# A change to a kernel

A Trainium2 kernel in raw Bass. Each change is traced through the code before it is run; then its result is given, and at the end why.

## The inputs

From the reference program:

~~~python
kernel_name = 'mk_xattn_ffn_d1_seqx_r8_339f2f'
~~~

The reference program's inputs, by name, type and shape:

~~~text
x: float32 [16, 56, 256]
ctx_2048: float32 [16, 1500, 256]
L0_xattn_q_w: float32 [256, 2048]
L0_xattn_q_b: float32 [2048]
L0_xattn_k_w: float32 [256, 2048]
L0_xattn_k_b: float32 [2048]
L0_xattn_v_w: float32 [256, 2048]
L0_xattn_v_b: float32 [2048]
L0_xattn_ki_w: float32 [256, 2048]
L0_xattn_ki_b: float32 [2048]
L0_xattn_vi_w: float32 [256, 2048]
L0_xattn_vi_b: float32 [2048]
L0_xattn_o_w: float32 [2048, 256]
L0_xattn_o_b: float32 [256]
L0_xattn_nq_s: float32 [2048]
L0_xattn_nkt_s: float32 [2048]
L0_xattn_nki_s: float32 [2048]
L0_ffn_router_w: float32 [32, 256]
L0_ffn_expert_bias: float32 [32]
L0_ffn_gate_w: float32 [32, 128, 256]
L0_ffn_up_w: float32 [32, 128, 256]
L0_ffn_down_w: float32 [32, 256, 128]
L0_ffn_shared_gate_w: float32 [128, 256]
L0_ffn_shared_up_w: float32 [128, 256]
L0_ffn_shared_down_w: float32 [256, 128]
~~~

## The kernel

This version passes the check below. Parts that the changes do not touch are left out, as marked.

~~~python
import concourse.bass as bass
from concourse import mybir
from contextlib import ExitStack
F32 = mybir.dt.float32
F32R = mybir.dt.float32r
ACT = mybir.ActivationFunctionType
ALU = mybir.AluOpType
ds = bass.ds
P = 128
B, S, DIM = 16, 56, 256
NC = DIM // P
N = B * S
H, D = 16, 128
INNER = H * D
N_IMG, L = 257, 1500
GB = 4
NG = B // GB
GN = GB * S
HS = H * S
HALF = HS // 2
IMG_TILES = -(-N_IMG // P)
TXT_TILES = -(-(L - N_IMG) // P)
# ... lines 23 to 30 stand in the diff
E, K_TOP, I = 32, 4, 128
ALPHA = 7.0
SMALL = {"qb": 0, "nq": 16, "kb": 32, "nk": 64, "vb": 96, "ob": 128, "end": 130}
# ... lines 34 to 40 stand in the diff
    return t % ring if t < TILES - 1 else ring
def rank_slot(t):
    s = int(t >= IMG_TILES)
# ... lines 44 to 49 stand in the diff
    if t >= ring:
        return 0, t - ring
    return 1, max(k for k in range(TILES - 1) if k % ring == t)
def layer_norm(nc, ctx, tag, xT, keep, banks):
    sem = lambda n: ctx.enter_context(nc.semaphore(f"{tag}_{n}"))
    sums, centred, squared, var, var_eps, rstd, rstd_wide, done = [
        sem(n) for n in ("sums", "centred", "squared", "var", "var_eps", "rstd", "rstd_wide", "done")]
# ... lines 57 to 60 left out
    def tensor(pe, ones, ident, meanwhile=(lambda: None, lambda: None)):
        for half in range(2):
# ... lines 63 to 82 left out
    def vector(dve, meanwhile=(lambda: None, lambda: None)):
# ... lines 84 to 97 left out
        for c in range(NC):
            nc.vector.tensor_tensor(keep(c), keep(c), wide, ALU.mult).then_inc(done, 1)
# ... lines 100 to 103 left out
def build(nc, xT_in, ctx_in, qw_in, kw_in, kwb_in, vw_in, small_in, router_in, bias_in, ffn_in, out):
    ctx = ExitStack()
    with ctx:
        def sb(name, shape, dt=F32, stack=ctx):
            return stack.enter_context(nc.sbuf_tensor(name, shape, dt))
        def sem(name, stack=ctx):
            return stack.enter_context(nc.semaphore(name))
        probs_dram = nc.dram_tensor("probs_by_expert", [E + 1, N], F32, kind="Internal").ap()
        psum = ctx.enter_context(nc.psum_tensor("psum", [P, 8, 512], F32))
        xT = sb("xT", [P, NC, N])
        ident = sb("ident", [P, P])
        ones = sb("ones", [P, P])
        minus_half = sb("minus_half", [P, 16])
        attn = ExitStack()
        with attn:
            small = sb("small", [P, SMALL["end"]], stack=attn)
            key_scale = sb("key_scale", [P, 2, H], stack=attn)
            bias_cols = sb("bias_cols", [P, H, 4], stack=attn)
            bias_high = sb("bias_high", [P, H, 4], F32R, attn)
            bias_low = sb("bias_low", [P, H, 4], F32R, attn)
            v_bias = sb("v_bias", [P, H], stack=attn)
            x_high = sb("x_high", [P, NC, N], F32R, attn)
            x_low = sb("x_low", [P, NC, N], F32R, attn)
            gram_high = sb("gram_high", [P, 2, NC, DIM], F32R, attn)
            gram_low = sb("gram_low", [P, 2, NC, DIM], F32R, attn)
            twice_wb = sb("twice_wb", [P, 2, DIM], stack=attn)
# ... lines 130 to 144 stand in the diff
        sem = lambda n: ctx.enter_context(nc.semaphore(n))
        KW = 4
        WB = DIM + 2
# ... lines 148 to 152 left out
        bb_ready, cols_ready, cols_wide = sem("bb_ready"), sem("cols_ready"), sem("cols_wide")
        GRAM = 3
# ... lines 155 to 160 stand in the diff
        gram_high_ready, gram_split = sem("gram_high_ready"), sem("gram_split")
        x_high_ready, x_split = sem("x_high_ready"), sem("x_split")
        ln_pe, ln_dve, ln_pool, ln_done = layer_norm(
# ... lines 164 to 177 left out
        @block.gpsimd
        def _(gp):
# ... lines 180 to 185 stand in the diff
            ln_pool(gp, minus_half)
        @block.tensor
        def _(pe):
            def gram(heads):
                for h in heads:
                    pe.wait_ge(kw_split, h + 1)
                    for s in range(2):
                        high, low = [x[:, h % 2, s * WB:(s + 1) * WB] for x in (kw_high, kw_low)]
                        for c in range(NC):
                            out, cols = psum[:, GRAM + s * NC + c, 0:WB], slice(c * P, (c + 1) * P)
# ... lines 196 to 209 left out
            nc.tensor.matmul(psum[:, 0, 0:2], ones[:, :], bb_cols[:, :], start=True, stop=True).then_inc(cols_wide, 1)
        @block.scalar
        def _(act):
            def split(heads):
                for h in heads:
                    act.wait_ge(kw_loaded[h % KW], 16 * (h // KW + 1))
                    if h >= 2:
                        act.wait_ge(kw_used, h - 1)
                    nc.scalar.activation(kw_high[:, h % 2, :], kw[:, h % KW, :], ACT.Copy).then_inc(kw_high_ready, 1)
# ... lines 219 to 222 left out
            for c in range(NC):
                act.wait_ge(ln_done, c + 1)
                nc.scalar.activation(x_high[:, c, :], xn[:, c, :], ACT.Copy).then_inc(x_high_ready, 1)
# ... lines 226 to 230 left out
        def _(dve):
            dve.wait_ge(const_ready, 1)
            nc.vector.tensor_copy(ones_r[:, :], ones[:, :])
            nc.vector.tensor_scalar(rank_w[:, :, :], ones[:, 0:1].to_broadcast([P, RANK_RING, P]), 0.0, None,
                                    ALU.mult).then_inc(scale_ready, 1)
            dve.wait_ge(scale_ready, 1)
            for s in range(2):
                for row in (32 * s, 64 + 32 * s):
                    nc.vector.tensor_copy(rank_w[row:row + 1, 2 * s:2 * s + 2, :],
                                          ones[row:row + 1, :].unsqueeze(1).to_broadcast([1, 2, P]))\
                        .then_inc(scale_ready, 1)
            dve.wait_ge(small_loaded, 16)
            for s in range(2):
                nc.vector.scalar_tensor_tensor(key_scale[:, s, :], nk[:, s, :], float(D) ** -0.5, nq, ALU.mult,
                                               ALU.mult).then_inc(scale_ready, 1)
            dve.wait_ge(scale_ready, 7)
            for s in range(2):
                for i in range(2):
                    nc.vector.tensor_tensor(bias_cols[:, :, s + 2 * i], kb[:, s, :], key_scale[:, s, :], ALU.mult)\
                        .then_inc(bias_ready, 1)
            nc.vector.tensor_tensor(v_bias[:, :], vb[:, 0, :], vb[:, 1, :], ALU.add).then_inc(scale_ready, 1)
            dve.wait_ge(bias_high_ready, 1)
            dve.wait_ge(bias_ready, 4)
            nc.vector.tensor_tensor(bias_low[:, :, :], bias_cols[:, :, :], bias_high[:, :, :].bitcast(F32),
                                    ALU.subtract).then_inc(bias_split, 1)
            for s in range(2):
# ... lines 257 to 269 stand in the diff
                nc.vector.tensor_tensor(x_low[:, c, :], xn[:, c, :], x_high[:, c, :].bitcast(F32), ALU.subtract)\
                    .then_inc(x_split, 1)
            split(range(9, H))
            dve.wait_ge(gram_high_ready, 1)
            nc.vector.tensor_copy(wb_cols[:, :], psum[:, GRAM:GRAM + 4, DIM]).then_inc(cols_ready, 1)
            nc.vector.tensor_tensor(gram_low[:, :, :, :].rearrange("p s c n -> p (s c) n"),
                                    psum[:, GRAM:GRAM + 4, 0:DIM],
                                    gram_high[:, :, :, :].bitcast(F32).rearrange("p s c n -> p (s c) n"),
                                    ALU.subtract).then_inc(gram_split, 1)
            dve.wait_ge(cols_wide, 1)
            nc.vector.tensor_scalar(twice_wb[:, :, :], psum[:, 1:3, 0:DIM], 2.0, None, ALU.mult).then_inc(gram_split, 1)
# ... lines 281 to 287 stand in the diff
        names = {}
        def sem(n):
            names[n] = ctx.enter_context(nc.semaphore(n))
            return names[n]
# ... lines 292 to 298 stand in the diff
        is_safe = sb("is_safe", [1, 1], mybir.dt.int32)
# ... lines 300 to 313 left out
        stage = sb("stage", [P, STAGE_RING + 1, 2 * DIM])
        q_square = stage[:, 2, 0:2 * GN].rearrange("p (a n) -> p a n", a=2)
        square_w_ring = stage[:, 3, 0:WRING * (1 + 2 * H)].rearrange("p (a n) -> p a n", a=WRING)
        c_high = sb("c_high", [P, CTX_RING + 1, 2 * DIM], F32R)
        c_low = sb("c_low", [P, CTX_RING + 1, 2 * DIM], F32R)
# ... lines 319 to 324 stand in the diff
        p_high = sb("p_high", [P, 2, HALF], F32R)
        p_low = sb("p_low", [P, 2, HALF], F32R)
        zeros = sb("zeros", [P, 1])
        p_sum = sb("p_sum", [P, 4, HALF])
        p_sum_high = sb("p_sum_high", [P, HALF], F32R)
        p_sum_low = sb("p_sum_low", [P, HALF], F32R)
        taken = lambda i, col, cols: shared[:, i, col:col + cols]
# ... lines 332 to 334 left out
        r_high, r_low = [[taken(i, 2 * WCOLS, RCOLS), taken(i, 2 * WCOLS + RCOLS, RCOLS), flat2(parts[:, :, :]),
                          taken(i, 2 * WCOLS + 2 * RCOLS, RCOLS)] for i, parts in enumerate((p_high, p_low))]
        ow_high, ow_low = [[taken(i, 2 * WCOLS + 3 * RCOLS, DIM), c[:, CTX_RING, 0:DIM], c[:, CTX_RING, DIM:2 * DIM],
                            sums[:, 0:DIM]] for i, (c, sums) in enumerate(((c_high, p_sum_high), (c_low, p_sum_low)))]
# ... lines 339 to 345 stand in the diff
        flat = q_raw[:, :, :].rearrange("p h n -> p (h n)")
# ... lines 347 to 351 left out
        inverse = p_low[:, 0, 0:2 * TILES].rearrange("p (t r) -> p t r", r=2)
        negative = p_low[:, 1, 0:2 * HS // P]
# ... lines 354 to 362 left out
        zeros_stored = sem("zeros_stored")
        ctx_high, ctx_low, ctx_twice, stage_used = sem("ctx_high"), sem("ctx_low"), sem("ctx_twice"), sem("stage_used")
        gram_done, norm_summed, key_norm = sem("gram_done"), sem("norm_summed"), sem("key_norm")
        u_high_ready, u_split = sem("u_high_ready"), sem("u_split")
        scores_done, exp_done, probs_split, av_done = (
            sem("scores_done"), sem("exp_done"), sem("probs_split"), sem("av_done"))
        sum_added, sum_high_ready, sum_split = sem("sum_added"), sem("sum_high_ready"), sem("sum_split")
        sum_wide, recip_ready, o_copied, o_scaled = sem("sum_wide"), sem("recip_ready"), sem("o_copied"), sem("o_scaled")
# ... lines 371 to 384 left out
        y_done, y_added = sem("y_done"), sem("y_added")
# ... lines 386 to 392 stand in the diff
            body(GB * g, 0, False, True)
# ... lines 394 to 424 left out
        def _(sp):
            def load_tile(it, t):
                back, k = before(t, STAGE_RING)
                sp.wait_ge(stage_used, TILES * (it - back) + k + 1 + CREDIT["stage_used"])
                sp.dma_start(stage[:, slot(t, STAGE_RING), :], ctx_in[ds(TILES * it + t, 1), :, :]
                             .rearrange("a p n -> p (a n)")).then_inc(ctx_loaded[slot(t, STAGE_RING)], 16)
# ... lines 431 to 436 left out
            def load_rank(it, t):
                i, (back, k) = rank_slot(t)
                sp.wait_ge(scores_done, UNITS * (it - back) + 2 * k + 2 + CREDIT["scores_done"])
# ... lines 440 to 442 left out
            def maxima(it, bl):
# ... lines 444 to 455 left out
                for s in range(2):
                    for row in (32 * s + 1, 32 * s + 2):
                        sp.dma_start(rank_rows[row:row + 1, ds(bl, 1), :].rearrange("p a n -> p (a n)").bitcast(F32),
                                     negative_dram[ds(it, 1), 7 * s:7 * s + 7, :].rearrange("a k n -> a (k n)"))\
                            .then_inc(max_stored, 16)
            def no_maxima():
# ... lines 462 to 476 stand in the diff
                    for t in range(TILES):
                        load_tile(*ahead(GB * g + j, t + PREP))
# ... lines 479 to 482 left out
        def _(pe):
            pe.sem_inc(scores_done, CREDIT["scores_done"])
            pe.sem_inc(av_done, CREDIT["av_done"])
# ... lines 486 to 495 left out
            def queries(g):
# ... lines 497 to 499 left out
                def products(h, i, nth, last):
                    pe.wait_ge(w_low_ready, w_index(g, 0, h) + 1 + CREDIT["w_low"])
                    pe.wait_ge(q_copied, H * g + h - 1 + CREDIT["q_copied"])
                    for c in range(NC):
                        cols = slice(c * P, (c + 1) * P)
# ... lines 505 to 531 left out
            def absorb(g):
                def products(h, i, nth, last):
# ... lines 534 to 539 left out
                    for s in range(2):
                        for c in range(NC):
                            cols = slice(s * DIM + c * P, s * DIM + (c + 1) * P)
# ... lines 543 to 558 left out
            def scores(it, bl, u):
                t, half = divmod(u, 2)
                s, k = int(t >= IMG_TILES), slot(t, CTX_RING)
                cols = slice(half * HALF, (half + 1) * HALF)
                if t in (0, IMG_TILES):
                    pe.wait_ge(u_split, 4 * it + 2 * s + half + 1)
# ... lines 565 to 569 left out
                pe.wait_ge(exp_done, UNITS * it + u - 1 + CREDIT["exp_done"])
                out = psum[:, SC + half, 0:HALF]
                for c in range(NC):
                    w = slice(c * P, (c + 1) * P)
                    three(out, c_high[:, k, w], c_low[:, k, w], u_high[:, 2 * s + c, cols], u_low[:, 2 * s + c, cols],
                          c == 0, False)
                nc.tensor.matmul(out, rank_w[:, rank_slot(t)[0], :], rank_rows[:, ds(bl, 1), cols].rearrange("p a n -> p (a n)"),
                                 start=False, stop=True).then_inc(scores_done, 1)
# ... lines 578 to 587 stand in the diff
                                 p_high[0:n, half, :], p_low[0:n, half, :], first, last_tile)
                last.then_inc(av_done, 1)
            def sums(it, s, half):
# ... lines 591 to 593 left out
                nc.tensor.matmul(psum[:, SUM, 0:HALF], ones_r[:, :], p_sum_high[:, :], start=True, stop=False)
                nc.tensor.matmul(psum[:, SUM, 0:HALF], ones_r[:, :], p_sum_low[:, :], start=False, stop=True)\
# ... lines 596 to 619 left out
            def outputs(g):
                def values(h, i, nth, last):
# ... lines 622 to 624 left out
                    for k in range(4):
                        cols, r = slice(k * P, (k + 1) * P), slice(k * GN, (k + 1) * GN)
# ... lines 627 to 629 left out
                def project(h, i, nth, last):
                    pe.wait_ge(v_split, H * g + h + 1 + CREDIT["v_split"])
                    for c in range(NC):
                        cols = slice(c * P, (c + 1) * P)
# ... lines 634 to 640 left out
            def maxima(it, bl):
                pe.wait_ge(max_u_split, it + 1)
                for t in range(TILES):
# ... lines 644 to 650 left out
                    for half in range(2):
                        cols = slice(half * HALF, (half + 1) * HALF)
# ... lines 653 to 670 left out
            pe.wait_ge(start_ready, START_STEPS)
            for t in range(PREP - 1):
                gram(0, t)
            with pe.Fori(0, NG) as g:
                pe.wait_ge(y_added, g + CREDIT["y_added"])
                queries(g)
                absorb(g)
                pe.wait_ge(u_copied, H * (g + 1) + CREDIT["u_copied"])
# ... lines 679 to 685 stand in the diff
            act.sem_inc(exp_done, CREDIT["exp_done"])
            act.sem_inc(q_copied, CREDIT["q_copied"])
            act.sem_inc(u_copied, CREDIT["u_copied"])
            act.sem_inc(v_copied, CREDIT["v_copied"])
            act.sem_inc(o_copied, CREDIT["o_copied"])
            def copy(out, in_, **kw):
                return nc.scalar.activation(out, in_, ACT.Copy, **kw)
            def loaded(g, phase, i, nth):
                act.wait_ge(w_loaded[i], 16 * (3 * (H // WRING) * g + (H // WRING) * phase + nth + 1))
            def queries(g):
# ... lines 696 to 705 left out
                copy(q_rms_wide[:, :], psum[:, 2, 0:GN]).then_inc(q_wide_copied, 1)
            def absorb(g):
                def ready(h, i, nth, last):
                    loaded(g, 1, i, nth)
                    act.wait_ge(w_used, 2 * H * g + H + h - WRING + 1 + CREDIT["w_used"])
                    for s in range(2):
                        cols = slice(s * DIM, (s + 1) * DIM)
# ... lines 713 to 715 left out
                    copy(r_high[i][:, 0:GN], q_hat[:, i, :]).then_inc(q_high_ready, 1)
# ... lines 717 to 724 left out
            def prepare(it, t):
                k, st = slot(t, CTX_RING), slot(t, STAGE_RING)
                per = len([x for x in range(TILES) if slot(x, STAGE_RING) == st])
                nth = len([x for x in range(t) if slot(x, STAGE_RING) == st])
                act.wait_ge(ctx_loaded[st], 16 * (per * it + nth + 1))
                act.wait_ge(av_done, last_unit_of_buffer(it, t))
                copy(c_high[:, k, :], stage[:, st, :]).then_inc(ctx_high, 1)
            def split_u(it, bl, s, half):
                last = UNITS * (it - 1) + (2 * IMG_TILES if s == 0 else UNITS)
                act.wait_ge(scores_done, last + CREDIT["scores_done"])
                cols = slice(half * HALF, (half + 1) * HALF)
                copy(u_high[:, 2 * s:2 * s + 2, cols], rows_uo[:, ds(4 * bl + 2 * s, 2), cols])\
                    .then_inc(u_high_ready, 1)
            def exponentials(it, u):
                t, half = divmod(u, 2)
# ... lines 740 to 763 stand in the diff
                        split_u(it, bl, 0, half)
                for step in range(UNITS):
# ... lines 766 to 769 left out
                    if step % 2 == 0:
# ... lines 771 to 778 stand in the diff
                for step in range(3):
                    carried(it, bl, step)
            def outputs(g):
                def ready(h, i, nth, last):
                    loaded(g, 2, i, nth)
                    act.wait_ge(v_done, H * g + h - WRING + 1 + CREDIT["v_done"])
                    copy(w_high[i], v_stage[:, i, 0:WCOLS]).then_inc(w_high_ready, 1)
                    act.wait_ge(o_scaled, 4 * GB * (g + 1) + CREDIT["o_scaled"])
                    uo = rows_uo[:, :, ds(h * S, S)].rearrange("p (b r) q -> p r b q", b=GB)
                    copy(r_high[i].rearrange("p (r b q) -> p r b q", r=4, b=GB), uo).then_inc(o_high_ready, 1)
                def take(h, i, nth, last):
                    act.wait_ge(v_done, H * g + h + 1 + CREDIT["v_done"])
                    act.wait_ge(v_split, H * g + h - WRING + 1 + CREDIT["v_split"])
                    nc.scalar.activation(v_out[:, i, :], psum[:, i, 0:GN], ACT.Identity,
                                         bias=v_bias[:, ds(h, 1)]).then_inc(v_copied, 1)
                heads(act, take, ready)
            def maxima(it, bl):
                act.wait_ge(max_scores, TILES * it + CREDIT["max_scores"])
                copy(u_high[:, :, :], rows_uo[:, ds(4 * bl, 4), :]).then_inc(max_u_high, 1)
                for t in range(TILES):
                    act.wait_ge(max_loaded, 16 * (TILES * it + t + 1))
                    act.wait_ge(max_scores, TILES * it + t + CREDIT["max_scores"])
                    copy(c_high[:, MAX_SLOT, :], stage[:, MAX_SLOT, :]).then_inc(max_high, 1)
# ... lines 802 to 817 left out
        def _(dve):
            dve.sem_inc(probs_split, CREDIT["probs_split"])
            dve.sem_inc(stage_used, CREDIT["stage_used"])
# ... lines 821 to 830 left out
            def sub(out, a, b):
                return nc.vector.tensor_tensor(out, a, b, ALU.subtract)
# ... lines 833 to 862 left out
            def judge(g):
# ... lines 864 to 866 left out
                dve.wait_ge(bound_step, BOUND_STEPS * g + 5)
# ... lines 868 to 893 left out
            def prepare(it, t):
                k, st, s, T = slot(t, CTX_RING), slot(t, STAGE_RING), int(t >= IMG_TILES), TILES * it + t
                dve.wait_ge(ctx_high, T + 1)
                sub(c_low[:, k, :], stage[:, st, :], c_high[:, k, :].bitcast(F32)).then_inc(ctx_low, 1)
                return T, k, st, s
            def norm_terms(it, t):
                k, st, s, T = slot(t, CTX_RING), slot(t, STAGE_RING), int(t >= IMG_TILES), TILES * it + t
                dve.wait_ge(ctx_low, T + 1)
                nat = slice(DIM, 2 * DIM)
# ... lines 903 to 908 stand in the diff
                return t % 2 if t < TILES - 1 else 0
            def norm(it, t):
                T = TILES * it + t
                dve.wait_ge(gram_done, T + 1)
                dve.wait_ge(stage_used, T + 1 + CREDIT["stage_used"])
                twice = c_twice[:, par_of(t), :]
                nc.vector.tensor_tensor_reduce(out=twice, in0=psum[:, GRAM, 0:DIM], in1=twice,
                                               scale=1.0 / INNER, scalar=key_lin[:, par_of(t):par_of(t) + 1],
                                               op0=ALU.mult, op1=ALU.add, accum_out=key_ms[:, t:t + 1])\
                    .then_inc(norm_summed, 1)
            def split_u(it, bl, s, half):
                dve.wait_ge(u_high_ready, 4 * it + 2 * s + half + 1)
# ... lines 921 to 930 stand in the diff
                dve.wait_ge(sum_added, UNITS * it + last + 1 + CREDIT["sum_added"])
# ... lines 932 to 934 left out
                sub(p_sum_low[:, :], p_sum[:, 2 * s + half, :], p_sum_high[:, :].bitcast(F32)).then_inc(sum_split, 1)
            def reciprocal(it, s, half, part):
                n = 4 * it + 2 * s + half
                cols = slice(part * (HALF // 2), (part + 1) * (HALF // 2))
# ... lines 939 to 941 left out
                r = nc.vector.reciprocal(recip[:, cols], psum[:, SUM, cols])
                if part == 1:
                    r.then_inc(recip_ready, 1)
# ... lines 945 to 951 stand in the diff
                    .then_inc(o_scaled, 1)
# ... lines 953 to 960 left out
            def body(it, bl, has_prev, has_next):
                if not has_prev:
                    for half in range(2):
# ... lines 964 to 972 stand in the diff
                        norm(*ahead(it, step // 2 + 1))
                        prepare(*ahead(it, step // 2 + PREP))
                    else:
                        norm_terms(*ahead(it, step // 2 + PREP))
                    if has_prev:
                        set_end(it - 1, bl - 1, 1, step - 1)
                    set_end(it, bl, 0, step - 8)
# ... lines 980 to 986 stand in the diff
                def ready(h, i, nth, last):
# ... lines 988 to 991 left out
                    uo = rows_uo[:, :, ds(h * S, S)].rearrange("p (b r) q -> p r b q", b=GB)
                    wide = lambda x: x.rearrange("p (r b q) -> p r b q", r=4, b=GB)
                    sub(wide(r_low[i]), uo, wide(r_high[i].bitcast(F32))).then_inc(o_split, 1)
                def take(h, i, nth, last):
# ... lines 996 to 1000 left out
                    sub(v_low[:, i % 2, :], v_out[:, i, :], v_high[:, i % 2, :].bitcast(F32)).then_inc(v_split, 1)
# ... lines 1002 to 1008 left out
            def maxima(it, bl):
                MAX_STEPS = 4
                dve.wait_ge(max_u_high, it + 1)
                sub(u_low[:, :, :], rows_uo[:, ds(4 * bl, 4), :], u_high[:, :, :].bitcast(F32)).then_inc(max_u_split, 1)
                nat = slice(DIM, 2 * DIM)
                for t in range(TILES):
# ... lines 1015 to 1023 left out
                    nc.vector.tensor_tensor(max_twice, stage[:, MAX_SLOT, nat], c_low[:, MAX_SLOT, nat].bitcast(F32),
                                            ALU.add).then_inc(max_terms, 1)
                    dve.wait_ge(max_terms, 2 * T + 2)
                    dve.wait_ge(max_scores, T + 1 + CREDIT["max_scores"])
                    nc.vector.tensor_tensor_reduce(out=max_twice, in0=psum[:, GRAM, 0:DIM], in1=max_twice,
                                                   scale=1.0 / INNER, scalar=max_lin[:, one], op0=ALU.mult,
                                                   op1=ALU.add, accum_out=max_ms[:, one]).then_inc(max_summed, 1)
                    dve.wait_ge(max_rooted, T + 1)
                    dve.wait_ge(max_tile_done, T + CREDIT["max_tile_done"])
                    for half in range(2):
                        run, src = max_run[0:n, 2 * s + half, :], psum[0:n, SC + half, 0:HALF]
# ... lines 1035 to 1040 left out
                nc.vector.tensor_tensor(max_inverse, max_ms, max_root, ALU.mult).then_inc(max_steps, 1)
# ... lines 1042 to 1044 left out
                sub(inverse[:, :, 1], max_inverse, inverse[:, :, 0].bitcast(F32)).then_inc(max_steps, 1)
# ... lines 1046 to 1050 left out
                nc.vector.tensor_scalar(negative, max_cols, -1.0, None, ALU.mult).then_inc(max_found, 1)
                dve.wait_ge(max_stored, 64 * (it + 1))
            def no_maxima():
# ... lines 1054 to 1056 left out
                dve.sem_inc(max_summed, GB * TILES)
                dve.sem_inc(max_tile_done, GB * TILES)
# ... lines 1059 to 1076 stand in the diff
                norm_terms(0, t)
                if t == 0:
# ... lines 1079 to 1087 left out
        def _(gp):
            gp.sem_inc(sum_added, CREDIT["sum_added"])
            gp.sem_inc(q_scaled, CREDIT["q_scaled"])
            gp.sem_inc(q_split, CREDIT["q_split"])
            def absorb(g):
                def scale(h, i, nth, last):
                    gp.wait_ge(q_wide_copied, g + 1)
                    gp.wait_ge(q_split, H * g + h - WRING + 1 + CREDIT["q_split"])
                    nc.gpsimd.tensor_tensor(q_hat[:, i, :], q_raw[:, ds(h, 1), :].rearrange("p a n -> p (a n)"),
                                            q_rms_wide[:, :], ALU.mult).then_inc(q_scaled, 1)
                def split(h, i, nth, last):
                    gp.wait_ge(q_high_ready, H * g + h + 1)
                    nc.gpsimd.tensor_tensor(r_low[i][:, 0:GN], q_hat[:, i, :], r_high[i][:, 0:GN].bitcast(F32),
                                            ALU.subtract).then_inc(q_split, 1)
                heads(gp, split, scale)
            def outputs(g):
                def split(h, i, nth, last):
                    gp.wait_ge(w_high_ready, 2 * H * g + H + h + 1)
                    nc.gpsimd.tensor_tensor(w_low[i], v_stage[:, i, 0:WCOLS], w_high[i].bitcast(F32), ALU.subtract)
                    gp.wait_ge(ow_high_ready, H * g + h + 1)
                    nc.gpsimd.tensor_tensor(ow_low[i], v_stage[:, i, WCOLS:VCOLS], ow_high[i].bitcast(F32),
                                            ALU.subtract).then_inc(w_low_ready, 1)
# ... lines 1110 to 1114 left out
            def add(it, u):
# ... lines 1116 to 1154 left out
def experts(nc, router_in, bias_in, ffn_in, out, probs_dram, psum, xT, ident, ones, minus_half):
    ctx = ExitStack()
    with ctx:
        sb = lambda n, s, dt=F32: ctx.enter_context(nc.sbuf_tensor(n, s, dt))
        sem = lambda n: ctx.enter_context(nc.semaphore(n))
        RT = N // P
# ... lines 1161 to 1164 left out
        x_high, x_low = sb("ffn_x_high", [P, NC, N], F32R), sb("ffn_x_low", [P, NC, N], F32R)
# ... lines 1166 to 1173 left out
        probs = sb("router_probs", [P, RT, E])
# ... lines 1175 to 1193 left out
        ln_pe, ln_dve, ln_pool, ln_done = layer_norm(
# ... lines 1195 to 1238 left out
        def _(pe):
# ... lines 1240 to 1259 left out
            def gate_up(k, j):
# ... lines 1261 to 1264 left out
                for m in range(2):
                    for c in range(NC):
                        cols = slice(m * DIM + c * P, m * DIM + (c + 1) * P)
# ... lines 1268 to 1271 left out
            def down(k, j, start, stop):
                i, half, v = j // 2, j % 2, 2 * RING * k + j
                pe.wait_ge(h_split, v + 1 + credit["h_split"])
                for c in range(NC):
                    cols = slice(2 * DIM + c * P, 2 * DIM + (c + 1) * P)
# ... lines 1277 to 1290 left out
        def _(act):
            copy = lambda out, in_: nc.scalar.activation(out, in_, ACT.Copy)
# ... lines 1293 to 1301 left out
            def split(e, i, k_loads):
                act.wait_ge(w_loaded[i], 16 * k_loads)
                act.wait_ge(down_done, 2 * (e - RING + 1) + credit["down_done"])
                copy(w_high[:, i, :], w_stage[:, i, :]).then_inc(w_high_ready, 1)
# ... lines 1306 to 1325 left out
        def _(dve):
# ... lines 1327 to 1385 left out
            def split(e, i):
                dve.wait_ge(w_high_ready, e + 1)
                V.tensor_tensor(w_low[:, i, :], w_stage[:, i, :], w_high[:, i, :].bitcast(F32), ALU.subtract)\
                    .then_inc(w_split, 1)
# ... lines 1390 to 1395 left out
            def multiply(v, half):
# ... lines 1397 to 1399 left out
                V.tensor_tensor(h[:, half, :], up[:, half, :], scaled_gate[:, half, :], ALU.mult).then_inc(h_ready, 1)
# ... lines 1401 to 1420 left out
            for c in range(NC):
                at = xT[:, c, :].rearrange("p (h n) -> p h n", h=2)
                acc = psum[:, DOWN:DOWN + 4, 0:HN].rearrange("p (h c) n -> p h c n", h=2)[:, :, c, :]
                V.tensor_tensor(at, at, acc, ALU.add).then_inc(out_ready, 1)
SOFTPLUS_STEPS = 20
ROUTER_STEPS = 33
def _layouts(a):
# ... lines 1428 to 1431 left out
    tiles = np.zeros((B, TILES, P, DIM), np.float32)
    start = 0
# ... lines 1434 to 1439 stand in the diff
    packed[:B * TILES, :, DIM:] = flat
# ... lines 1441 to 1473 left out
~~~

## The check

Each version is built for the chip and then run in the instruction-level simulator with its race detector on. The run must end, and the outputs must be finite and agree with the reference within bounds. A version can fail by a data race, a semaphore race, a deadlock, NaN or inf, wrong values, a read of memory that it has not written, or a refusal by the build. The simulator fills memory that was never written with NaN and refuses most reads of bytes that still belong to an earlier tile. The race detector takes semaphore waits and drains, with what follows from them, as order. Queue order serves between TensorE's matmuls and transposes, except in the row-tile case below; on another engine it does not order a compute instruction's write after an earlier compute instruction's read, whatever the distance. It also counts as data races, when nothing orders them, two engines on one PSUM bank and 32-partition quadrant, reads included; two matmuls from different row tiles of one tiling mode into one bank and quadrant; and two Pool instructions in which different Q7 cores both read or both write the same 16 partitions, the cores being counted from each operand's start partition. A wait on an engine's compute instruction covers its earlier compute instructions. Most reads of SBUF or PSUM bytes last written under another tensor's name are refused, padding included.

## Change 1, to the kernel above

~~~diff
--- before.py
+++ after.py
@@ -23,8 +23,11 @@
 TILES = IMG_TILES + TXT_TILES
 ROWS = [min(P, N_IMG - P * t) for t in range(IMG_TILES)] + \
        [min(P, L - N_IMG - P * t) for t in range(TXT_TILES)]
+LONE = IMG_TILES - 1
+assert ROWS[LONE] == 1
 PREP = 2
 UNITS = 2 * TILES
+AVERAGES = UNITS - 2
 TOK = 112
 NTOK = N // TOK
 EPS_RMS, EPS_LN = 1e-6, 1e-5
@@ -34,7 +37,7 @@
 STAGE_RING, CTX_RING, WRING = 3, 4, 4
 RANK_RING = 4
 SAFE_SCORE = 79.0
-CREDIT = {"scores_done": UNITS, "av_done": UNITS, "exp_done": 2, "probs_split": 2, "sum_added": 2,
+CREDIT = {"scores_done": UNITS, "av_done": AVERAGES, "exp_done": 2, "probs_split": 2, "sum_added": 2,
           "sum_split": 4, "stage_used": TILES, "u_text_copied": 2, "o_copied": 2, "w_low": WRING, "w_used": WRING, "y_done": WRING, "v_done": WRING, "q_copied": 2, "squares_summed": WRING,
           "q_scaled": 2, "u_copied": 2, "v_copied": WRING, "v_split": WRING, "q_split": WRING, "y_added": 1, "recip_ready": 1, "o_scaled": 1, "norm_summed": 1, "max_tile_done": 1, "judgement_read": 1, "sum_wide": 1, "max_scores": 1}
 def slot(t, ring):
@@ -44,6 +47,8 @@
     start, end = (0, IMG_TILES) if s == 0 else (IMG_TILES, TILES)
     mine = lambda k: 2 * s + (k - start) % 2
     return mine(t), (0, t - 2) if t - 2 >= start else (1, max(k for k in range(start, end) if mine(k) == mine(t)))
+def averaged(u):
+    return u + 1 - min(max(u + 1 - 2 * LONE, 0), 2)
 def before(t, ring):
     if t == TILES - 1:
         return 1, t
@@ -130,15 +135,16 @@
             bb_eps = sb("bb_eps", [P, 2], stack=attn)
             ones_r = sb("ones_r", [P, P], F32R, attn)
             rank_w = sb("rank_w", [P, RANK_RING, P], F32R, attn)
+            square_w = sb("square_w", [P, H, 1 + 2 * H], stack=attn)
             prologue(nc, xT_in, kwb_in, small_in, psum, xT, ident, ones, minus_half, small, key_scale, bias_cols,
                      bias_high, bias_low, v_bias, x_high, x_low, gram_high, gram_low, twice_wb, bb_eps, ones_r,
-                     rank_w)
+                     rank_w, square_w)
             attention(nc, ctx_in, qw_in, kw_in, vw_in, psum, xT, ident, ones, minus_half, small, key_scale,
                       bias_high, bias_low, v_bias, x_high, x_low, gram_high, gram_low, twice_wb, bb_eps, ones_r,
-                      rank_w)
+                      rank_w, square_w)
         experts(nc, router_in, bias_in, ffn_in, out, probs_dram, psum, xT, ident, ones, minus_half)
 def prologue(nc, xT_in, kwb_in, small_in, psum, xT, ident, ones, minus_half, small, key_scale, bias_cols, bias_high,
-             bias_low, v_bias, x_high, x_low, gram_high, gram_low, twice_wb, bb_eps, ones_r, rank_w):
+             bias_low, v_bias, x_high, x_low, gram_high, gram_low, twice_wb, bb_eps, ones_r, rank_w, square_w):
     ctx = ExitStack()
     with ctx:
         sb = lambda n, s, dt=F32: ctx.enter_context(nc.sbuf_tensor(n, s, dt))
@@ -155,6 +161,7 @@
         xn = sb("xn", [P, NC, N])
         x_loaded, small_loaded = sem("x_loaded"), sem("small_loaded")
         kw_loaded = [sem(f"kw_loaded{i}") for i in range(KW)]
+        square_w_zero, square_w_ready = sem("square_w_zero"), sem("square_w_ready")
         kw_used, const_ready, ident_ready = sem("kw_used"), sem("const_ready"), sem("ident_ready")
         scale_ready, bias_ready, bias_high_ready, bias_split = (
             sem("scale_ready"), sem("bias_ready"), sem("bias_high_ready"), sem("bias_split"))
@@ -180,6 +187,7 @@
             nc.gpsimd.memset(ident[:, :], 0.0).then_inc(ident_ready, 1)
             nc.gpsimd.memset(ones[:, :], 1.0).then_inc(const_ready, 1)
             nc.gpsimd.memset(minus_half[:, :], -0.5).then_inc(const_ready, 1)
+            nc.gpsimd.memset(square_w[:, :, :], 0.0).then_inc(square_w_zero, 1)
             gp.wait_ge(ident_ready, 1)
             nc.gpsimd.affine_select(out=ident[:, :], in_=ident[:, :], compare_op=ALU.not_equal, fill=1.0, base=0,
                                     pattern=[[-1, P]], channel_multiplier=1).then_inc(const_ready, 1)
@@ -257,13 +265,20 @@
                 nc.vector.tensor_tensor_reduce(out=bb_products[:, s, :], in0=kb[:, s, :], in1=kb[:, s, :], scale=1.0,
                                                scalar=0.0, op0=ALU.mult, op1=ALU.add, accum_out=bb_cols[:, s:s + 1])\
                     .then_inc(bb_ready, 1)
+            def square_weights():
+                dve.wait_ge(square_w_zero, 1)
+                dve.wait_ge(scale_ready, 7)
+                nc.vector.tensor_copy(square_w[:, :, 0], ones[:, 0:H]).then_inc(square_w_ready, 1)
+                for h in range(H):
+                    nc.vector.tensor_tensor(square_w[:, h, 1 + 2 * h:3 + 2 * h], key_scale[:, :, h], key_scale[:, :, h],
+                                            ALU.mult).then_inc(square_w_ready, 1)
             def split(heads):
                 for h in heads:
                     dve.wait_ge(kw_high_ready, h + 1)
                     nc.vector.tensor_tensor(kw_low[:, h % 2, :], kw[:, h % KW, :], kw_high[:, h % 2, :].bitcast(F32),
                                             ALU.subtract).then_inc(kw_split, 1)
             split(range(0, 2))
-            ln_dve(dve, (lambda: split(range(2, 4)), lambda: split(range(4, 7))))
+            ln_dve(dve, (lambda: split(range(2, 4)), lambda: (split(range(4, 7)), square_weights())))
             split(range(7, 9))
             for c in range(NC):
                 dve.wait_ge(x_high_ready, c + 1)
@@ -281,7 +296,7 @@
             nc.vector.tensor_scalar(bb_eps[:, :], psum[:, 0, 0:2], 1.0 / INNER, EPS_RMS, ALU.mult, ALU.add)\
                 .then_inc(gram_split, 1)
 def attention(nc, ctx_in, qw_in, kw_in, vw_in, psum, xT, ident, ones, minus_half, small, key_scale, bias_high,
-              bias_low, v_bias, x_high, x_low, gram_high, gram_low, twice_wb, bb_eps, ones_r, rank_w):
+              bias_low, v_bias, x_high, x_low, gram_high, gram_low, twice_wb, bb_eps, ones_r, rank_w, square_w):
     ctx = ExitStack()
     with ctx:
         sb = lambda n, s, dt=F32: ctx.enter_context(nc.sbuf_tensor(n, s, dt))
@@ -292,7 +307,6 @@
         rows_uo = sb("rows_uo", [P, GB * 4, HS])
         rank_rows = sb("rank_rows", [P, GB, HS], F32R)
         q_raw = sb("q_raw", [P, H, GN])
-        square_w = sb("square_w", [P, H, 1 + 2 * H])
         bound_sq = sb("bound_sq", [TOK, 2])
         bound_max = sb("bound_max", [TOK, 1])
         bound_row = sb("bound_row", [1, 1])
@@ -319,6 +333,7 @@
         c_twice = sb("c_twice", [P, 2, DIM])
         junk = sb("junk", [P, DIM], mybir.dt.bfloat16)
         key_lin = sb("key_lin", [P, 2])
+        lone_row = sb("lone_row", [P, NC])
         key_ms = sb("key_ms", [P, TILES])
         key_rms = sb("key_rms", [P, TILES])
         probs = sb("probs", [P, 2, HALF])
@@ -339,7 +354,7 @@
         bias_wide_high, bias_wide_low = [c[:, CTX_RING, :].rearrange("p (r a b) -> p r a b", r=WRING, a=4)
                                          for c in (c_high, c_low)]
         recip = sb("recip", [P, HALF])
-        BOUND_STEPS, START_STEPS = 5, 7
+        BOUND_STEPS, START_STEPS = 5, 4
         O, SC, GRAM, SUM = 0, 4, 6, 7
         inverse_dram = nc.dram_tensor("inverse_rms", [B * TILES, 2, P], F32, kind="Internal").ap()
         negative_dram = nc.dram_tensor("negative_maxima", [B, 2 * HS // P, P], F32, kind="Internal").ap()
@@ -386,7 +401,7 @@
         block = ctx.enter_context(nc.Block())
         def last_unit_of_buffer(it, t):
             back, k = before(t, CTX_RING)
-            return UNITS * (it - back) + 2 * k + 2 + CREDIT["av_done"]
+            return AVERAGES * (it - back) + averaged(2 * k + 1) + CREDIT["av_done"]
         def w_index(g, phase, h):
             return 3 * H * g + H * phase + h
         def batches(eng, g, body, tail):
@@ -462,15 +477,15 @@
                 sp.sem_inc(max_loaded, 16 * GB * TILES)
                 sp.sem_inc(max_listed, 32 * GB)
                 sp.sem_inc(max_stored, 64 * GB)
+            for t in range(PREP):
+                load_tile(0, t)
             sp.wait_ge(start_ready, START_STEPS)
             sp.dma_start(inverse_dram.rearrange("a r n -> (a r n)").rearrange("(p n) -> p n", p=P),
                          p_sum[:, :, :].rearrange("p a n -> p (a n)")[:, 0:B * TILES * 2]).then_inc(zeros_stored, 16)
-            for t in range(PREP):
-                load_tile(0, t)
-            sp.wait_ge(zeros_stored, 16)
             with sp.Fori(0, NG) as g:
                 load_weights(g, 0, qw_in, w_stage, DIM)
                 load_weights(g, 1, kw_in, w_stage, 2 * DIM)
+                sp.wait_ge(zeros_stored, 16)
                 where_unsafe(sp, g, maxima, no_maxima)
                 with sp.Fori(0, GB) as j:
                     load_rank(GB * g + j, 0)
@@ -578,10 +593,12 @@
             def average(it, u):
                 t, half = divmod(u, 2)
                 s, k, n = int(t >= IMG_TILES), slot(t, CTX_RING), ROWS[t]
+                if t == LONE:
+                    return
                 pe.wait_ge(probs_split, UNITS * it + u + 1 + CREDIT["probs_split"])
-                first, last_tile = t in (0, IMG_TILES), t in (IMG_TILES - 1, TILES - 1)
-                if first:
-                    pe.wait_ge(o_copied, 4 * it + 2 * s + half - 1 + CREDIT["o_copied"])
+                first, last_tile = t in (0, IMG_TILES), t in (LONE - 1, TILES - 1)
+                if t == 0:
+                    pe.wait_ge(o_copied, 2 * it + half - 1 + CREDIT["o_copied"])
                 for c in range(NC):
                     w = slice(DIM + c * P, DIM + (c + 1) * P)
                     last = three(psum[:, O + 2 * half + c, 0:HALF], c_high[0:n, k, w], c_low[0:n, k, w],
@@ -679,7 +696,7 @@
                 pe.wait_ge(u_text_copied, H * (g + 1) + CREDIT["u_text_copied"])
                 where_unsafe(pe, g, maxima, no_maxima)
                 batches(pe, g, body, tail)
-                pe.wait_ge(o_copied, 4 * GB * (g + 1) + CREDIT["o_copied"])
+                pe.wait_ge(o_copied, 2 * GB * (g + 1) + CREDIT["o_copied"])
                 outputs(g)
         @block.scalar
         def _(act):
@@ -740,24 +757,24 @@
                 act.wait_ge(scores_done, UNITS * it + u + 1 + CREDIT["scores_done"])
                 if half == 0:
                     act.wait_ge(key_norm, TILES * it + t + 1)
-                act.wait_ge(av_done, UNITS * it + u - 1 + CREDIT["av_done"])
+                act.wait_ge(av_done, AVERAGES * it + averaged(u - 2) + CREDIT["av_done"])
                 act.wait_ge(probs_split, UNITS * it + u - 1 + CREDIT["probs_split"])
                 act.wait_ge(sum_added, UNITS * it + u - 1 + CREDIT["sum_added"])
                 src = psum[:, SC + half, 0:HALF]
-                nc.scalar.activation(p_high[:, half, :], src, ACT.Exp, scale=key_rms[:, t:t + 1])
+                if t != LONE:
+                    nc.scalar.activation(p_high[:, half, :], src, ACT.Exp, scale=key_rms[:, t:t + 1])
                 nc.scalar.activation(probs[:, half, :], src, ACT.Exp, scale=key_rms[:, t:t + 1]).then_inc(exp_done, 1)
-            def copy_o(it, bl, s, half):
-                last = 2 * (IMG_TILES if s == 0 else TILES) - 2 + half
-                act.wait_ge(av_done, UNITS * it + last + 1 + CREDIT["av_done"])
-                act.wait_ge(u_split, 4 * it + 2 * s + half + 1)
+            def copy_o(it, bl, half):
+                act.wait_ge(av_done, AVERAGES * it + averaged(UNITS - 2 + half) + CREDIT["av_done"])
+                act.wait_ge(u_split, 4 * it + 2 + half + 1)
                 cols = slice(half * HALF, (half + 1) * HALF)
-                copy(rows_uo[:, ds(4 * bl + 2 * s, 2), cols], psum[:, O + 2 * half:O + 2 * half + 2, 0:HALF])\
+                copy(rows_uo[:, ds(4 * bl + 2, 2), cols], psum[:, O + 2 * half:O + 2 * half + 2, 0:HALF])\
                     .then_inc(o_copied, 1)
             def carried(it, bl, step):
                 if step == 0:
                     exponentials(it - 1, UNITS - 1)
                 if step in (1, 2):
-                    copy_o(it - 1, bl - 1, 1, step - 1)
+                    copy_o(it - 1, bl - 1, step - 1)
             def body(it, bl, has_prev, has_next):
                 if not has_prev:
                     for half in range(2):
@@ -771,8 +788,6 @@
                         prepare(*ahead(it, step // 2 + PREP))
                     if step in (1, 2):
                         split_u(it, bl, 1, step - 1)
-                    if step in (7, 8):
-                        copy_o(it, bl, 0, step - 7)
                     if has_next and step in (16, 18):
                         split_u(it + 1, bl + 1, 0, (step - 16) // 2)
             def tail(it, bl):
@@ -903,6 +918,8 @@
                 nc.vector.tensor_tensor_reduce(out=junk[:, :], in0=stage[:, st, nat], in1=twice_wb[:, s, :],
                                                scale=1.0 / INNER, scalar=bb_eps[:, s:s + 1], op0=ALU.mult,
                                                op1=ALU.add, accum_out=key_lin[:, par_of(t):par_of(t) + 1])
+                if t == LONE:
+                    nc.vector.tensor_copy(lone_row[:, :], stage[:, st, 0:DIM].rearrange("p (c n) -> p c n", c=NC)[:, :, 0])
                 nc.vector.tensor_tensor(c_twice[:, par_of(t), :], stage[:, st, nat], c_low[:, k, nat].bitcast(F32),
                                         ALU.add).then_inc(stage_used, 1)
             def par_of(t):
@@ -921,10 +938,20 @@
                 cols = slice(half * HALF, (half + 1) * HALF)
                 sub(u_low[:, 2 * s:2 * s + 2, cols], rows_uo[:, ds(4 * bl + 2 * s, 2), cols],
                     u_high[:, 2 * s:2 * s + 2, cols].bitcast(F32)).then_inc(u_split, 1)
-            def split_probs(it, u):
-                half = u % 2
+            def split_probs(it, bl, u):
+                t, half = divmod(u, 2)
                 dve.wait_ge(exp_done, UNITS * it + u + 1 + CREDIT["exp_done"])
-                sub(p_low[:, half, :], probs[:, half, :], p_high[:, half, :].bitcast(F32)).then_inc(probs_split, 1)
+                if t != LONE:
+                    sub(p_low[:, half, :], probs[:, half, :], p_high[:, half, :].bitcast(F32)).then_inc(probs_split, 1)
+                    return
+                dve.wait_ge(stage_used, TILES * it + t + 1 + CREDIT["stage_used"])
+                dve.wait_ge(av_done, AVERAGES * it + averaged(u - 2) + CREDIT["av_done"])
+                dve.wait_ge(u_split, 4 * it + half + 1)
+                for c in range(NC):
+                    last = nc.vector.scalar_tensor_tensor(
+                        rows_uo[:, ds(4 * bl + c, 1), half * HALF:(half + 1) * HALF].rearrange("p a n -> p (a n)"),
+                        probs[:, half, :], lone_row[:, c:c + 1], psum[:, O + 2 * half + c, 0:HALF], ALU.mult, ALU.add)
+                last.then_inc(probs_split, 1)
             def split_sum(it, s, half):
                 last = 2 * (IMG_TILES if s == 0 else TILES) - 2 + half
                 n = 4 * it + 2 * s + half
@@ -945,7 +972,10 @@
             def scale_o(it, bl, s, half):
                 n = 4 * it + 2 * s + half
                 dve.wait_ge(recip_ready, n + 1 + CREDIT["recip_ready"])
-                dve.wait_ge(o_copied, n + 1 + CREDIT["o_copied"])
+                if s == 0:
+                    dve.wait_ge(probs_split, UNITS * it + 2 * LONE + half + 1 + CREDIT["probs_split"])
+                else:
+                    dve.wait_ge(o_copied, 2 * it + half + 1 + CREDIT["o_copied"])
                 cols = slice(half * HALF, (half + 1) * HALF)
                 at = rows_uo[:, ds(4 * bl + 2 * s, 2), cols]
                 nc.vector.tensor_tensor(at, at, recip[:, :].unsqueeze(1).to_broadcast([P, 2, HALF]), ALU.mult)\
@@ -964,9 +994,9 @@
                         split_u(it, bl, 0, half)
                 for step in range(UNITS):
                     if has_prev and step == 0:
-                        split_probs(it - 1, UNITS - 1)
+                        split_probs(it - 1, bl - 1, UNITS - 1)
                     if step >= 1:
-                        split_probs(it, step - 1)
+                        split_probs(it, bl, step - 1)
                     if step in (1, 2):
                         split_u(it, bl, 1, step - 1)
                     if step % 2 == 0:
@@ -980,7 +1010,7 @@
                     if has_next and step in (16, 18):
                         split_u(it + 1, bl + 1, 0, (step - 16) // 2)
             def tail(it, bl):
-                split_probs(it - 1, UNITS - 1)
+                split_probs(it - 1, bl - 1, UNITS - 1)
                 for step in range(10):
                     set_end(it - 1, bl - 1, 1, step)
             def outputs(g):
@@ -1059,18 +1089,9 @@
                 dve.sem_inc(max_steps, 4 * GB)
                 dve.sem_inc(max_found, GB)
             nc.vector.memset(zeros[:, :], 0.0).then_inc(start_ready, 1)
-            dve.wait_ge(start_ready, 1)
             nc.vector.memset(p_sum[:, :, :], 0.0).then_inc(start_ready, 1)
             nc.vector.memset(key_ms[:, :], 0.0).then_inc(start_ready, 1)
             nc.vector.memset(key_lin[:, :], 0.0).then_inc(start_ready, 1)
-            nc.vector.memset(square_w[:, :, :], 0.0).then_inc(start_ready, 1)
-            dve.wait_ge(start_ready, 5)
-            nc.vector.memset(square_w[:, :, 0], 1.0).then_inc(start_ready, 1)
-            for h in range(H):
-                for s in range(2):
-                    last = nc.vector.tensor_tensor(square_w[:, h, 1 + 2 * h + s:2 + 2 * h + s], key_scale[:, s, h:h + 1],
-                                                   key_scale[:, s, h:h + 1], ALU.mult)
-            last.then_inc(start_ready, 1)
             dve.wait_ge(start_ready, START_STEPS)
             for t in range(PREP):
                 prepare(0, t)
@@ -1434,6 +1455,7 @@
     for t, n in enumerate(ROWS):
         tiles[:, t, :n] = context[:, start:start + n]
         start += n
+    tiles[:, LONE] = tiles[:, LONE, 0:1]
     packed = np.zeros((B * TILES + PREP, P, 2 * DIM), np.float32)
     flat = tiles.reshape(B * TILES, P, DIM)
     packed[:B * TILES, :, 0:DIM] = flat.reshape(-1, P, NC, P).transpose(0, 3, 2, 1).reshape(-1, P, DIM)
~~~

### Trace

1. Hunks in order.
   - Constants: LONE=2, UNITS=26, AVERAGES=24, credit of `av_done` now 24, new `averaged`.
   - `square_w` moves to the `attn` stack; Pool zeroes it and DVE fills it in the prologue.
   - New `lone_row` [P,2]. START_STEPS goes from 7 to 4.
   - `last_unit_of_buffer` counts in AVERAGES.
   - SP: first `load_tile` calls come before the `start_ready` wait, and the `zeros_stored` wait moves into the loop.
   - PE `average` skips tile 2; `o_copied` counts 2 per item.
   - ACT: no `p_high` for tile 2, no image `copy_o`.
   - DVE: copies `lone_row`, `split_probs` finishes the image output into `rows_uo`, `scale_o` waits change, start memsets shrink.
   - Host: tile 2 has its only row repeated over 128 rows.

2. Numbers: N_IMG=257 gives IMG_TILES=3 and ROWS[2]=257-256=1, so the assert holds. TXT_TILES=10, TILES=13. `averaged`: u=-2 gives -1, 2 gives 3, 3 gives 4, 4 gives 4, 5 gives 4, 6 gives 5, 25 gives 24. This matches a PE that increments for every unit but 4 and 5.

3. Is the mathematics the same? `stage[p, c*128+n]` holds row n, dimension c*128+p, by the host transpose. So `[:, :, 0]` gives lone_row[p,c] = x[0, c*128+p]. The average writes bank O+2*half+c with partition equal to dimension, since `c_high[0:n, k, w]` is stationary. `probs` has keys on partitions; the host copy makes all 128 keys of tile 2 equal, so the scores, `key_ms` and `key_rms` of every partition equal those of row 0. Hence `probs*lone_row + psum` is the missing rank-one term, per partition and in fp32. The overlapping numpy assignment broadcasts (16,1,256) from row 0 and is well defined.

4. Do the repeated rows spoil the sum or the maxima? The maxima read `psum[0:n, ...]` with n=1. The body of Pool `add` is left out. Zero rows had no zero exponential either, since an exponential is never zero, so a full-tile sum would already have been wrong before the change.

5. Legality of `scalar_tensor_tensor`: in0 is SBUF, the scalar is [P,1] SBUF, in1 is PSUM, the output is SBUF. The Trainium skill allows a Vector instruction one tensor input from PSUM, and there is exactly one. All starts are at partition 0. Shapes are [128,448] throughout.

6. PSUM order at unit 4: DVE waits `av_done` 24*it+3+24, so average units 0, 1 and 2 have ended and banks 0,1 are final. Unit 5 waits for 4 and reads banks 2,3. While unit 4 is being read, PE may write unit 3 into banks 2,3, which are different banks. Tile 3 overwrites with `first`; its `o_copied` wait is gone. PE waits `probs_split` 26*it+6+1+2 at u=6, which includes the increment of unit 4, placed on the last read. For u=7 it includes unit 5. No collision.

7. t==0 in `average`: item 1, half 0 waits 2+0-1+2=3, one real copy, namely text half 0 of item 0. Half 1 waits 4, two copies. Item 0 needs 1 and 2, met by the credit. `outputs` waits 8*(g+1)+2, and ACT makes 2 copies for each of 4 items. Consistent.

8. `p_high` reuse: u=6 waits `averaged(4)`=4, which covers unit 2, the last reader of half 0. u=0 of item 1 waits 24-1+24, or 23 real, which is unit 24. `p_low` follows through `exp_done`. `probs[:,0]`: u=6 waits `probs_split` 26*it+5+2, so the DVE reads of unit 4 are over.

9. Context slot 2: tile 6 reuses the slot of tile 2, and `last_unit_of_buffer` now gives `averaged(5)`=4, which ends with unit 3. Could ACT overwrite `c_high` slot 2 while scores 4 and 5 still read it? ACT reaches `prepare` for t=6 at step 8 (8//2+2). The exponential calls are in left-out lines, but `carried` takes unit 25 of the earlier item at step 0, so unit 6 is taken by step 7 and waits `scores_done` 26*it+7+26. Scores 4 and 5 are thus complete. The Gram reads of tile 2 precede `key_norm` for that tile, which the exponential of unit 4 awaits. DVE reads of `c_low` slot 2 precede `norm(3)`, behind `key_norm` of tile 3. The overwrite is ordered by ACT's own earlier waits.

10. `lone_row`: written in `norm_terms` at step 1 of the item, before the `stage_used` increment, so the SP reload is held. `split_probs` waits `stage_used` 13*it+3+13, the exact increment after that copy. Rewriting in the next item needs the old reads ended: DVE has by then waited `exp_done` of unit 7, and ACT's unit 7 waited `probs_split` 26*it+6+2, which includes unit 5. Ordered without leaning on queue order.

11. `rows_uo` image rows: DVE writes them at steps 5 and 6. The reads by ACT (`u_high`) and DVE (`u_low`) end with `u_split` 4*it+half+1, which is awaited. `scale_o` for s=0 waits `probs_split` 26*it+4+half+1+2, the write of the same half; it runs from step 8 on, after units 4 and 5 were issued. No self-deadlock.

12. New cycle? The `av_done` wait on DVE equals the one that ACT made before `exp_done` of the same unit, already awaited, so it can add no cycle. `stage_used` and `u_split` come from earlier DVE instructions.

13. `copy_o` for text: `averaged(24)`=23 and `averaged(25)`=24, the final averages of each half. `u_split` 4*it+2+half+1 equals the old expression at s=1.

14. `square_w`: the Pool memset precedes `square_w_zero`, awaited by DVE. `scale_ready` 7 covers five `rank_w` steps and two `key_scale` writes. Column 0 copies `ones`, and columns 1+2h and 2+2h take both squares, as the removed loop did. The readers are left out; the tensor keeps its name, and the prologue's block ends before attention begins. It adds 2112 bytes during the prologue only; attention trades it and gains 8 bytes.

15. START_STEPS: four increments remain (zeros, `p_sum`, `key_ms`, `key_lin`). The old count 5+1+1=7 shows no hidden increment. The removed wait at 1 stood between writes to distinct tensors.

16. SP: tile 0 waits `stage_used` -13+9+1+13=10, met by the credit of 13; slots 0 and 1 are outside `q_square` and the square ring. The zeros DMA reads `p_sum` and must end before Pool adds. `load_rank` stands after `zeros_stored`, and scores read `rank_w`; PE's wait for it lies in left-out lines. The repeated wait at 16 is harmless on a count that never falls.

17. Weighing: no fault is found. The riskiest new access is the overwrite of context slot 2 by tile 6; `act.wait_ge(scores_done, UNITS * it + u + 1 + CREDIT["scores_done"])` covers it. The residue is left-out waits on `av_done` or `p_sum` aliases. The forecast is a pass.

Verdict before the run: it passes the check (chance of passing: 86 in 100).

### Result

The version passed the check.

## Why change 1 passed

A near version failed with a semaphore race:

~~~text
SemaphoreRace: Activation (I-4953) waits for semaphore $173 av_done >= 30, which can be met by PE (I-2172) (incremented it to 30) and also by PE (I-2202) (incremented it to 31): on hardware the wait may pass after either.
~~~

From that version to this one:

~~~diff
--- before.py
+++ after.py
@@ -28,4 +28,5 @@
 PREP = 2
 UNITS = 2 * TILES
+AVERAGES = UNITS - 2
 TOK = 112
 NTOK = N // TOK
@@ -37,5 +38,5 @@
 RANK_RING = 4
 SAFE_SCORE = 79.0
-CREDIT = {"scores_done": UNITS, "av_done": UNITS, "exp_done": 2, "probs_split": 2, "sum_added": 2,
+CREDIT = {"scores_done": UNITS, "av_done": AVERAGES, "exp_done": 2, "probs_split": 2, "sum_added": 2,
           "sum_split": 4, "stage_used": TILES, "u_text_copied": 2, "o_copied": 2, "w_low": WRING, "w_used": WRING, "y_done": WRING, "v_done": WRING, "q_copied": 2, "squares_summed": WRING,
           "q_scaled": 2, "u_copied": 2, "v_copied": WRING, "v_split": WRING, "q_split": WRING, "y_added": 1, "recip_ready": 1, "o_scaled": 1, "norm_summed": 1, "max_tile_done": 1, "judgement_read": 1, "sum_wide": 1, "max_scores": 1}
@@ -47,4 +48,6 @@
     mine = lambda k: 2 * s + (k - start) % 2
     return mine(t), (0, t - 2) if t - 2 >= start else (1, max(k for k in range(start, end) if mine(k) == mine(t)))
+def averaged(u):
+    return u + 1 - min(max(u + 1 - 2 * LONE, 0), 2)
 def before(t, ring):
     if t == TILES - 1:
@@ -399,5 +402,5 @@
         def last_unit_of_buffer(it, t):
             back, k = before(t, CTX_RING)
-            return UNITS * (it - back) + 2 * k + 2 + CREDIT["av_done"]
+            return AVERAGES * (it - back) + averaged(2 * k + 1) + CREDIT["av_done"]
         def w_index(g, phase, h):
             return 3 * H * g + H * phase + h
@@ -592,5 +595,4 @@
                 s, k, n = int(t >= IMG_TILES), slot(t, CTX_RING), ROWS[t]
                 if t == LONE:
-                    pe.sem_inc(av_done, 1)
                     return
                 pe.wait_ge(probs_split, UNITS * it + u + 1 + CREDIT["probs_split"])
@@ -756,5 +758,5 @@
                 if half == 0:
                     act.wait_ge(key_norm, TILES * it + t + 1)
-                act.wait_ge(av_done, UNITS * it + u - 1 + CREDIT["av_done"])
+                act.wait_ge(av_done, AVERAGES * it + averaged(u - 2) + CREDIT["av_done"])
                 act.wait_ge(probs_split, UNITS * it + u - 1 + CREDIT["probs_split"])
                 act.wait_ge(sum_added, UNITS * it + u - 1 + CREDIT["sum_added"])
@@ -764,5 +766,5 @@
                 nc.scalar.activation(probs[:, half, :], src, ACT.Exp, scale=key_rms[:, t:t + 1]).then_inc(exp_done, 1)
             def copy_o(it, bl, half):
-                act.wait_ge(av_done, UNITS * it + UNITS - 2 + half + 1 + CREDIT["av_done"])
+                act.wait_ge(av_done, AVERAGES * it + averaged(UNITS - 2 + half) + CREDIT["av_done"])
                 act.wait_ge(u_split, 4 * it + 2 + half + 1)
                 cols = slice(half * HALF, (half + 1) * HALF)
@@ -944,5 +946,5 @@
                     return
                 dve.wait_ge(stage_used, TILES * it + t + 1 + CREDIT["stage_used"])
-                dve.wait_ge(av_done, UNITS * it + u - 1 + CREDIT["av_done"])
+                dve.wait_ge(av_done, AVERAGES * it + averaged(u - 2) + CREDIT["av_done"])
                 dve.wait_ge(u_split, 4 * it + half + 1)
                 for c in range(NC):
~~~

The easiest place to break was the count on `av_done` once PE stops averaging tile 2. The near version kept 26 counts per item by putting `pe.sem_inc(av_done, 1)` in the skipped unit. That increment hangs on no matmul, so nothing ties it to the completion of the matmuls before it. With the credit at 26, value 30 is the fourth increment of item 0 and 31 the fifth; in program order those are unit 3's last matmul and unit 4's bare increment, so likely the pair I-2172 and I-2202. The message says the wait for 30 could be met by either: the bare increment may land first, and then 30 arrives while unit 3's matmul is unfinished.

This version returns without any increment:

`if t == LONE:` / `return`

and every printed waiter counts 24 per item through `averaged`, which gives 4 for units 3, 4 and 5. Each `av_done` increment inside the loop then comes from `last.then_inc(av_done, 1)`, and matmuls complete in program order, as the PSUM page states. That page also says an increment on a sequencer-only instruction can fire while a matmul is in flight, so the message and the page agree.

On a chip. No chip run of this version is shown, and a pass in the simulator leaves that open.

The trace in hindsight. The forecast was right. Steps 2, 6 and 8 decided it: the recount of `averaged`, and the waits of units 4 to 6. The trace did not ask why the skipped unit must not increment; it only recorded that PE increments for every unit but 4 and 5.

Recounted: unit 6 of item 0 waits for 4+24=28, unit 3's matmul; item 1's half 0 waits for 2+0-1+2=3 on `o_copied`; START_STEPS has four increments left.

Steps 4, 9, 14 and 16 leaned on left-out lines: Pool `add`, ACT's exponential calls, the readers of `square_w`, PE's wait for `rank_w`. The pass settles these doubts for the simulator.

To carry over. When a change makes an engine skip a counted instruction, check that no bare `sem_inc` stands in for it, unless that increment is ordered after each wait that does not count it or after the increments that such a wait counts, and that every waiter's count then drops by the skipped units, since a bare increment does not by itself mark the completion of the matmuls before it.
